# A change to a kernel

A Trainium2 kernel in raw Bass. Each change is traced through the code before it is run; then its result is given, and at the end why.

## The inputs

From the reference program:

~~~python
kernel_name = 'mk_adaln_attn_ffn_d1_seqx_r8_e46ab3'
~~~

The reference program's inputs, by name, type and shape:

~~~text
x: float32 [32, 32, 512]
itok_B_0_15: int32 [32]
L0_cond_weights: float32 [16, 32, 32]
L0_attn_wq: float32 [512, 4096]
L0_attn_wk: float32 [512, 1024]
L0_attn_wv: float32 [512, 1024]
L0_attn_wo: float32 [4096, 512]
L0_cond2_weights: float32 [16, 32, 32]
L0_ffn_qweight: float32 [512, 512]
L0_ffn_weight_scale: float32 []
L0_ffn_bias: float32 [512]
~~~

## The kernel

This version passes the check below. Parts that the changes do not touch are left out, as marked.

~~~python
from contextlib import ExitStack
import numpy as np
import concourse.bass as bass
from concourse import mybir
F32 = mybir.dt.float32
F32R = mybir.dt.float32r
BF16 = mybir.dt.bfloat16
I32 = mybir.dt.int32
ALU = mybir.AluOpType
ACT = mybir.ActivationFunctionType
AX_X = mybir.AxisListType.X
P = 128
BATCH, T, HID = 32, 32, 512
HEADS, KV, HD = 32, 8, 128
CONDS = 16
REP = HEADS // KV
ROWS = BATCH * T
TILES = ROWS // P
BPT = P // T
KC = HID // P
HALF = ROWS // 2
TPU = TILES // 2
BPU = HALF // T
ITEMS = 1 + REP
SCALE = 1.0 / float(np.sqrt(HD))
MASKED = -1.0e30
FP8_MAX = 448.0
SHIFT = float(2 ** 20)
KEPT, BY_PE = 3, (2, 5)
BY_DVE = (0, 1, 3, 4, 6, 7)
DIVIDED = (1, 2, 5, 3, 4, 6, 7)
CLIPPED = (0, 1, 2, 5, 3, 4, 6, 7)
STORE_ORDER = (0, 1, 3, 2, 4, 6, 5, 7)
LEAST = 1.5 * 2.0 ** 14
C_SVAL, C_CSEL, C_BLOCK, C_COS, C_SIN, C_IDENT, C_TRI = 0, 4, 36, 40, 72, 104, 232
C_FIRST = C_COS
C_WIDTH = C_TRI + T
V_LATE = 7
V_SLOTS = 6
V_BEFORE = (9, 11, 15, 16)
BIAS_ROWS = 33
SOFT_STEPS = 7
PRODUCTS = 7
SUMS = 7
SUM_PRODUCT = (2, 3, 4, 5, 5, 6, 7)
ITEM_SUM = (3, 5, 6, 7)
def constant_table():
    theta, factor, hi_ff, lo_ff, orig_max = 500000.0, 8.0, 4.0, 1.0, 1024
    inv = 1.0 / theta ** (np.arange(0, HD, 2, dtype=np.float64) / HD)
    wavelen = 2.0 * np.pi / inv
    low_wl, high_wl = orig_max / lo_ff, orig_max / hi_ff
# ... lines 52 to 57 left out
    sign = np.where(np.arange(HD) < HD // 2, -1.0, 1.0).astype(np.float32)
    part = np.arange(P)
    table = np.zeros((P, C_WIDTH), np.float32)
    table[:, C_COS:C_COS + T] = np.cos(emb).T
    table[:, C_SIN:C_SIN + T] = np.sin(emb).T * sign[:, None]
    table[:, C_SVAL:C_SVAL + 4] = (P // T) * np.arange(4)[None, :] + part[:, None] // T
    table[:, C_CSEL:C_CSEL + T] = part[:, None] % T == np.arange(T)[None, :]
    table[:, C_BLOCK:C_BLOCK + 4] = part[:, None] // T == np.arange(4)[None, :]
    table[:, C_IDENT:C_IDENT + P] = np.eye(P)
    table[:, C_TRI:C_TRI + T] = np.where(np.arange(T)[None, :] > part[:, None] % T, MASKED, 0.0)
    return table
def build(nc, x, itok, conds, wq, wk, wv, wo, qweight, w_scale, bias, consts, v_mem, out):
    with ExitStack() as ctx:
        def sb(name, shape, dt=F32, area=ctx):
            return area.enter_context(nc.sbuf_tensor(name, shape, dt))
        def sem(name):
            return ctx.enter_context(nc.semaphore(name))
        cst = sb("cst", [P, C_WIDTH])
        ident_bf = sb("ident_bf", [P, P], BF16)
        xacc = sb("xacc", [P, TILES, HID])
        wbd2 = sb("wbd2", [P, TILES, BPT, T])
        wsc = sb("wsc", [P, 1])
# ... lines 80 to 117 left out
                wo_hi = sb("wo_hi", [P, REP, HID], F32R, steady)
                wo_lo = sb("wo_lo", [P, REP, HID], F32R, steady)
# ... lines 120 to 127 left out
        y_kept = sb("y_kept", [P, TPU, HID])
# ... lines 129 to 133 left out
        bank = [ctx.enter_context(nc.psum_tensor(f"bank{i}", [P, 512], F32)) for i in range(8)]
# ... lines 135 to 147 left out
        f_ps = [spare_ps, a_ps, bank[6], bank[7], b_ps, c_ps, d_ps, e_ps]
# ... lines 149 to 169 left out
        y_mm, y_copied, y_amax, tail_mm, tail_vec = (sem(n) for n in ("y_mm", "y_copied", "y_amax", "tail_mm", "tail_vec"))
# ... lines 171 to 173 left out
        f_mm, f_amax, f_kept, f_step, f_div_done, f_clip, result = (
            sem(n) for n in ("f_mm", "f_amax", "f_kept", "f_step", "f_div_done", "f_clip", "result"))
# ... lines 176 to 186 left out
        ident = cst[:, C_IDENT:C_IDENT + P]
# ... lines 188 to 216 left out
        def left_part(h, i):
            a11, a12 = raw_q[:, h, 0:2, 0:HD], raw_q[:, h, 2:4, 0:HD]
            a22 = raw_q[:, h, 2:4, HD:2 * HD]
            return (a11, w_sum[:, 1], w_sum[:, 2], a12, w_sum[:, 0], a22, w_sum[:, 3])[i]
        def item_out(h, k):
            return k_rot[:, h, :] if k == 0 else q_rot[:, item_row[k - 1], 2 * h + item_head[k - 1], :]
        def unit_of(g, h):
            return (g - 2, 1) if h == 0 else (g - 1, 0)
        late = [range(V_BEFORE[n], V_BEFORE[n + 1]) for n in range(3)]
        block = ctx.enter_context(nc.Block())
        @block.sync
        def _(sp):
# ... lines 229 to 231 left out
            for t in range(0, TILES, 2):
                sp.dma_start(xacc[:, t:t + 2, :], x_rows[t:t + 2].rearrange("t p h -> p t h")).then_inc(dma_x[t // 2], 16)
                if t == 2:
                    sp.dma_start(wv_raw[0], wv_v[:, :, 0:512]).then_inc(dma_wv[0], 16)
# ... lines 236 to 240 left out
            def store_values(i):
                n, t = divmod(i, TILES)
                sp.wait_ge(v_copied, i + 1)
                sp.dma_start(v_mem[t, :, n * 512:(n + 1) * 512], v_slot[i % V_SLOTS]).then_inc(dma_v[i % V_SLOTS], 16)
            def load_pair(g, h):
                sp.dma_start(raw_q[:, h], wq_v[:, :, bass.ds((2 * g + h) * 2 * HD, 2 * HD)]).then_inc(dma_q[h], 16)
            def load_values(g, r):
                sp.dma_start(v_st[r][:], v_rows[:, r * TPU:(r + 1) * TPU, bass.ds(g * HD, HD)]).then_inc(dma_vst[r], 16)
# ... lines 249 to 260 left out
            def half(g, h, last):
                n = 2 * g + h
                if not (isinstance(g, int) and g == KV - 1):
                    sp.wait_ge(wq_lo_done, PRODUCTS * (n + 1))
                    load_pair(g + 1, h)
                    if h == 0:
                        sp.wait_ge(wk_lo_done, g + 1)
                        sp.dma_start(raw_k[:], wk_v[:, :, bass.ds((g + 1) * HD, HD)]).then_inc(dma_k, 16)
                if h == 0 and not (isinstance(g, int) and g < 2):
                    sp.wait_ge(wo_lo_done, (g - 1) * REP)
                    sp.dma_start(raw_o[:], wo_v[:, bass.ds((g - 1) * REP, REP), :]).then_inc(dma_o, 16)
                if not (isinstance(g, int) and n < 2):
                    if not (isinstance(g, int) and n < 4):
                        sp.wait_ge(pv_mm, BPT * (n - 3))
                    load_values(g - 1, h)
            half(0, 0, None)
            for i in late[0]:
                store_values(i)
            half(0, 1, None)
            for i in late[1]:
                store_values(i)
            for i in range(V_SLOTS):
                sp.wait_ge(dma_v[i], 16 * len(range(i, V_BEFORE[2], V_SLOTS)))
            half(1, 0, None)
            for i in late[2]:
                store_values(i)
            for i in late[2]:
                sp.wait_ge(dma_v[i % V_SLOTS], 16 * (i // V_SLOTS + 1))
            half(1, 1, (0, 0))
# ... lines 290 to 300 left out
            for r in range(2):
                sp.wait_ge(pv_mm, BPT * (2 * (KV - 2) + r + 1))
                load_values(KV - 1, r)
            for t in STORE_ORDER:
                if t in BY_PE:
                    sp.wait_ge(act_result, BY_PE.index(t) + 1)
                else:
                    sp.wait_ge(result, BY_DVE.index(t) + 1)
                sp.dma_start(out_rows[t], xacc[:, t, :]).then_inc(dma_out, 16)
            sp.wait_ge(dma_out, 16 * TILES)
        @block.gpsimd
        def _(pool):
            def sum_weights(g, h):
                n = 2 * g + h
                pool.wait_ge(dma_q[h], 16 * (g + 1))
                if isinstance(g, int) and n == 0:
                    pool.wait_ge(sel_mm, TILES // 2)
                else:
                    pool.wait_ge(wq_lo_done, PRODUCTS * n)
                a11, a12 = raw_q[:, h, 0:2, 0:HD], raw_q[:, h, 2:4, 0:HD]
                a21, a22 = raw_q[:, h, 0:2, HD:2 * HD], raw_q[:, h, 2:4, HD:2 * HD]
                pool.tensor_tensor(w_sum[:, 0], a21, a22, ALU.add).then_inc(w_summed, 1)
                pool.tensor_tensor(w_sum[:, 2], a11, a21, ALU.subtract).then_inc(w_summed, 1)
                pool.wait_ge(w_summed, 4 * n + 1)
                pool.tensor_tensor(w_sum[:, 1], w_sum[:, 0], a11, ALU.subtract).then_inc(w_summed, 1)
                pool.wait_ge(w_summed, 4 * n + 3)
                pool.tensor_tensor(w_sum[:, 3], a12, w_sum[:, 1], ALU.subtract).then_inc(w_summed, 1)
            def q_low(g, h, i):
                n = PRODUCTS * (2 * g + h) + i
                pool.wait_ge(wq_hi_done, n + 1)
                pool.tensor_tensor(wq_lo[:, i], left_part(h, i), wq_hi[:, i].bitcast(F32), ALU.subtract).then_inc(wq_lo_done, 1)
            def k_low(g):
                pool.wait_ge(wk_hi_done, g + 1)
                pool.tensor_tensor(wk_lo[:], raw_k[:], wk_hi[:].bitcast(F32), ALU.subtract).then_inc(wk_lo_done, 1)
            def wo_low(g, h, lo):
                pool.wait_ge(wo_hi_done, g * REP + h + 1)
                hi = wo7_hi if lo is wo7_lo else wo_hi
                pool.tensor_tensor(lo[:, h, :], raw_o[:, h, :], hi[:, h, :].bitcast(F32), ALU.subtract).then_inc(wo_lo_done, 1)
            def rope_add(g, h, k):
                n = 5 * (2 * g + h) + k
                pool.wait_ge(rope_mul, n + 1)
                pool.tensor_tensor(item_out(h, k), item_out(h, k), q_swap[(h + k) % 2][:], ALU.add).then_inc(rope_done, 1)
            for c in range(KC):
                pool.wait_ge(wv_hi_done, c + 1)
                pool.tensor_tensor(wo_lo[:, c, :], raw_o[:, c, :], wo_hi[:, c, :].bitcast(F32), ALU.subtract).then_inc(wv_lo_done, 1)
            for c in range(KC):
                pool.wait_ge(wv_hi_done, KC + c + 1)
                pool.tensor_tensor(o_lo[:, c, :], wv_raw[1][:, c, :], o_hi[:, c, :].bitcast(F32), ALU.subtract).then_inc(wv_lo_done, 1)
            sum_weights(0, 0)
            for i in range(PRODUCTS):
                q_low(0, 0, i)
            k_low(0)
            def half(g, h, split_wo=None):
                follow = (g, 1) if h == 0 else (g + 1, 0)
                more = not (isinstance(g, int) and g == KV - 1 and h == 1)
                if more:
                    sum_weights(*follow)
                if split_wo is not None:
                    wo_low(split_wo, 0, wo_lo)
                    wo_low(split_wo, 1, wo_lo)
                rope_add(g, h, 0)
                if split_wo is not None:
                    wo_low(split_wo, 2, wo_lo)
                    wo_low(split_wo, 3, wo_lo)
                if more:
                    for i in range(4):
                        q_low(*follow, i)
                for k in range(1, 5):
                    rope_add(g, h, k)
                if more:
                    if h == 1:
                        k_low(g + 1)
                    for i in range(4, PRODUCTS):
                        q_low(*follow, i)
            half(0, 0)
            half(0, 1, split_wo=0)
            half(1, 0)
            half(1, 1)
            with pool.Fori(2, KV - 1) as g:
                half(g, 0)
                half(g, 1, split_wo=g - 1)
            half(KV - 1, 0)
            half(KV - 1, 1, split_wo=KV - 2)
            for head in range(REP):
                wo_low(KV - 1, head, wo7_lo)
        @block.scalar
        def _(act):
            def h_high(t):
                act.wait_ge(h_mm, t + 1)
                act.activation(hT_hi[:, :, t * P:(t + 1) * P], h_ps[t % 3][:].rearrange("p (c r) -> p c r", c=KC), ACT.Copy)
            def h_keep(t):
                act.activation(h_full[:, :, t * P:(t + 1) * P], h_ps[t % 3][:].rearrange("p (c r) -> p c r", c=KC),
                               ACT.Copy).then_inc(h_kept, 1)
            def wv_high(c):
                n = c // KC
                act.wait_ge(dma_wv[n], 16)
                act.activation(wv_hi[n][:, c % KC, :], wv_raw[n][:, c % KC, :], ACT.Copy).then_inc(wv_hi_done, 1)
            def t_high(i):
                act.wait_ge(t_full_done, i + 1)
                slot = (0, 2, 1, 3)[i]
                act.activation(t_hi[:, slot], t_full[:, slot], ACT.Copy).then_inc(t_hi_done, 1)
# ... lines 402 to 416 left out
            def q_high(g, h, i):
                n = 2 * g + h
                if i in (0, 3, 5):
                    act.wait_ge(dma_q[h], 16 * (g + 1))
                else:
                    act.wait_ge(w_summed, 4 * n + (0, 3, 2, 0, 1, 0, 4)[i])
                if not (isinstance(g, int) and n == 0):
                    act.wait_ge(prod_mm, PRODUCTS * (n - 1) + i + 1)
                act.activation(wq_hi[:, i], left_part(h, i), ACT.Copy).then_inc(wq_hi_done, 1)
            def k_high(g):
                act.wait_ge(dma_k, 16 * (g + 1))
                if not (isinstance(g, int) and g == 0):
                    act.wait_ge(key_mm, 2 * g)
                act.activation(wk_hi[:], raw_k[:], ACT.Copy).then_inc(wk_hi_done, 1)
            def wo_high(g, hi, heads=range(REP)):
                act.wait_ge(dma_o, 16 * (g + 1))
                if isinstance(g, int) and g == 0:
                    act.wait_ge(v_mm, TILES)
                elif hi is wo7_hi:
                    act.wait_ge(scores_mm, 2 * KV)
                else:
                    act.wait_ge(wo_mm, 2 * TPU * g)
                for head in heads:
                    act.activation(hi[:, head, :], raw_o[:, head, :], ACT.Copy).then_inc(wo_hi_done, 1)
            def swap(g, h, k):
                n = 5 * (2 * g + h) + k
                if isinstance(g, int) and n == 0:
                    act.wait_ge(t_lo_done, 4)
                if k == 0:
                    act.wait_ge(key_mm, 2 * g + h + 1)
                else:
                    act.wait_ge(sum_done, SUMS * (2 * g + h) + ITEM_SUM[k - 1])
                if not (isinstance(g, int) and n < 2):
                    act.wait_ge(rope_done, n - 1)
                ps, dst = item_ps[k], q_swap[(h + k) % 2]
                act.activation(dst[0:P // 2, :], ps[P // 2:P, :], ACT.Copy)
                act.activation(dst[P // 2:P, :], ps[0:P // 2, :], ACT.Copy).then_inc(swap_done, 1)
            def keep_first(g, h):
                act.wait_ge(prod_mm, PRODUCTS * (2 * g + h) + 1)
                act.activation(first_p[:], one_ps[:], ACT.Copy).then_inc(first_kept, 1)
            def exponent(g, r):
                u = 2 * g + r
                act.wait_ge(soft_step, SOFT_STEPS * u + 3)
                if isinstance(g, int) and u == 0:
                    act.wait_ge(dma_v[0], 16 * len(range(0, 2 * TILES, V_SLOTS)))
                act.activation(s_exp[:], s_nat[r][:], ACT.Exp, scale=SCALE).then_inc(exp_done, 1)
            def o_high(g, r, b, ps=o_ps, hi=o_hi):
                u = 2 * g + r
                act.wait_ge(pv_mm, BPT * u + b + 1)
                act.activation(by_batch(hi, b), by_tile(ps[b]), ACT.Copy).then_inc(o_hi_done, 1)
            q_high(0, 0, 0)
            for t in range(6, TILES):
                h_high(t)
                h_keep(t)
            for i in range(1, PRODUCTS):
                q_high(0, 0, i)
            k_high(0)
            for i in range(4):
                t_high(i)
            act.wait_ge(dma_const, 32)
            act.activation(ident_bf[:], ident, ACT.Copy).then_inc(const_done, 1)
            def half(g, h, last=None, soft=None, split_wo=None):
                follow = (g, 1) if h == 0 else (g + 1, 0)
                more = not (isinstance(g, int) and g == KV - 1 and h == 1)
                if split_wo is not None:
                    wo_high(split_wo, wo_hi, range(0, 2))
                swap(g, h, 0)
                if last is not None:
                    for b in range(BPT):
                        o_high(*last, b)
                keep_first(g, h)
                if split_wo is not None:
                    wo_high(split_wo, wo_hi, range(2, 4))
                if soft is not None:
                    exponent(*soft)
                if more:
                    for i in range(4):
                        q_high(*follow, i)
                swap(g, h, 1)
                swap(g, h, 2)
                if more:
                    q_high(*follow, 4)
                swap(g, h, 3)
                if more:
                    q_high(*follow, 5)
                swap(g, h, 4)
                if more:
                    q_high(*follow, 6)
                    if h == 1:
                        k_high(g + 1)
            half(0, 0)
            half(0, 1, split_wo=0)
            half(1, 0, soft=(0, 0))
            half(1, 1, last=(0, 0), soft=(0, 1))
            with act.Fori(2, KV - 1) as g:
                half(g, 0, last=(g - 2, 1), soft=(g - 1, 0))
                half(g, 1, last=(g - 1, 0), soft=(g - 1, 1), split_wo=g - 1)
            half(KV - 1, 0, last=(KV - 3, 1), soft=(KV - 2, 0))
            half(KV - 1, 1, last=(KV - 2, 0), soft=(KV - 2, 1), split_wo=KV - 2)
            for b in range(BPT):
                o_high(KV - 2, 1, b, o2_ps, o2_hi)
            wo_high(KV - 1, wo7_hi)
            exponent(KV - 1, 0)
            def scale_w8(c):
                act.wait_ge(dma_ffn, 16)
                if c >= 2:
                    act.wait_ge(w8_step, 2 * (c - 1))
                act.activation(tmp_scaled[c % 2], raw_w8[:, c, :], ACT.Abs, scale=SHIFT).then_inc(w8_scaled, 1)
            scale_w8(0)
            scale_w8(1)
            act.wait_ge(wo_mm, TPU * (2 * KV - 3))
            for b in range(BPT):
                o_high(KV - 1, 0, b, o2_ps)
            exponent(KV - 1, 1)
            scale_w8(2)
            scale_w8(3)
            def y_copy(t):
                act.wait_ge(y_mm, t + 1)
                act.activation(y_t(t), y_ps[t][:], ACT.Copy).then_inc(y_copied, 1)
# ... lines 536 to 543 left out
                for i in range(2):
                    dst = wT[:, 2 * i:2 * (i + 1), 2 * n * P:2 * (n + 1) * P].rearrange("p c (a o) -> p a c o", a=2)
                    act.activation(dst, src[:, :, 2 * i:2 * (i + 1), :], ACT.Copy).then_inc(wT_done, 1)
            for t in range(TILES):
                if t == 0:
                    act.wait_ge(tail_vec, 5)
                else:
                    act.activation(y_div(t), y_t(t), ACT.Copy, scale=col[:, 1:2]).then_inc(y_div_done, 1)
                act.activation(y_exp(t), y_t(t), ACT.Abs, scale=col[:, 2:3]).then_inc(y_exp_done, 1)
                if t == 1:
                    act.wait_ge(bias_done, 1)
                    act.activation(bias_parts, bias_sc, ACT.Copy).then_inc(bias_hi_done, 1)
            for t in range(KEPT):
                act.wait_ge(f_amax, t + 1)
                act.activation(f_keep(t), f_ps[t][:], ACT.Copy).then_inc(f_kept, 1)
            act.wait_ge(tail_vec, 8)
            act.activation(scaled_ident, ident, ACT.Copy, scale=col[:, 7:8]).then_inc(ident_scaled, 1)
            act.wait_ge(tail_vec, 9)
            for t in DIVIDED:
                act.activation(f_div(t), f_keep(t) if t < KEPT else f_ps[t][:], ACT.Copy,
                               scale=col[:, 9:10]).then_inc(f_div_done, 1)
            for n, t in enumerate(BY_PE):
                act.wait_ge(pe_sum, n + 1)
                act.activation(xacc[:, t, :], f_ps[n + 1][:], ACT.Copy).then_inc(act_result, 1)
        @block.tensor
        def _(pe):
            def raise_clock(count):
                for _ in range(count):
                    pe.matmul(bank[7][:], warm[:, 0:P], warm[:], start=True, stop=True)
            pe.wait_ge(warm_done, 1)
            raise_clock(11)
            def select(i):
                pe.wait_ge(sel_lhs, i + 1)
                if i == 0:
                    pe.wait_ge(dma_cond_w, 16)
                for part in range(2):
                    for k in range(4):
                        mm = pe.matmul(sel_ps[i][:, part * 64:(part + 1) * 64], selectors[:, i, k, part * BPT:(part + 1) * BPT, :],
                                       wcond[:, k, :], start=(k == 0), stop=(k == 3))
                mm.then_inc(sel_mm, 1)
            def mix(t):
                pe.wait_ge(wbd_done, t // 2 + 1)
                pe.wait_ge(dma_x[t // 2], 16)
                if t >= 3:
                    pe.wait_ge(h_lo_done, t - 2)
                for c in range(KC):
                    mm = pe.matmul(h_ps[t % 3][:, c * P:(c + 1) * P], xacc[:, t, c * P:(c + 1) * P],
                                   wbd1[:, t, :, :], start=True, stop=True)
                mm.then_inc(h_mm, 1)
            def values(i):
                n, t = divmod(i, TILES)
                hi, lo = wv_hi[n], wv_lo[n]
                if n == 1 and t == 0:
                    pe.wait_ge(wv_lo_done, 2 * KC)
                if i == 0:
                    pe.wait_ge(wbd2_done, TILES // 2)
                pe.wait_ge(h_lo_done, t + 1)
                if i >= 2:
                    pe.wait_ge(v_copied, i - 1)
                rows = slice(t * P, (t + 1) * P)
                for c in range(KC):
                    if i == 0:
                        pe.wait_ge(wv_lo_done, c + 1)
                    pe.matmul(v_ps[i % 2][:], hT_hi[:, c, rows], hi[:, c, :], start=(c == 0), stop=False)
                    pe.matmul(v_ps[i % 2][:], hT_hi[:, c, rows], lo[:, c, :], start=False, stop=False)
                    mm = pe.matmul(v_ps[i % 2][:], hT_lo[:, c, rows], hi[:, c, :], start=False, stop=(c == KC - 1))
                mm.then_inc(v_mm, 1)
            select(0)
# ... lines 612 to 628 left out
            def three_pass(dst, pairs):
                n = len(pairs)
                for i, ((l_hi, l_lo), (r_hi, r_lo)) in enumerate(pairs):
                    pe.matmul(dst, l_hi, r_hi, start=(i == 0), stop=False)
                    pe.matmul(dst, l_hi, r_lo, start=False, stop=False)
                    mm = pe.matmul(dst, l_lo, r_hi, start=False, stop=(i == n - 1))
                return mm
            def product(g, h, i):
                pe.wait_ge(wq_lo_done, PRODUCTS * (2 * g + h) + i + 1)
                r_hi, r_lo = right[i]
                three_pass(product_ps[i][:], [((wq_hi[:, i, c, :], wq_lo[:, i, c, :]), (r_hi[:, c, :], r_lo[:, c, :]))
                                              for c in range(2)]).then_inc(prod_mm, 1)
            def pair(g, h, last):
                n = 2 * g + h
                if isinstance(g, int) and n < 4:
                    pe.wait_ge(v_copied, V_BEFORE[n])
                else:
# ... lines 646 to 668 left out
            def key(g, h):
                pe.wait_ge(wk_lo_done, g + 1)
                if isinstance(g, int) and 2 * g + h == 0:
                    pe.wait_ge(h_kept, TILES)
                    pe.wait_ge(h_lo_done, TILES)
                else:
                    pe.wait_ge(rope_cos, 5 * (2 * g + h) - 4)
                    if h == 0:
                        pe.wait_ge(s_turned, 2 * g)
                three_pass(k_ps[:], [((wk_hi[:, c, :], wk_lo[:, c, :]), (hT_hi[:, c, half_rows[h]], hT_lo[:, c, half_rows[h]]))
                                     for c in range(KC)]).then_inc(key_mm, 1)
            def scores(g, r):
                if r == 0:
                    pe.wait_ge(rope_done, 5 * (2 * g + 2))
                for j in range(TPU):
                    for b in range(BPT):
                        cols = slice((j * BPT + b) * T, (j * BPT + b + 1) * T)
                        mm = pe.matmul(s_ps[r][T * b:T * (b + 1), j * P:(j + 1) * P], k_rot[:, r, cols], q_rot[:, r, :, cols],
                                       start=True, stop=True)
                mm.then_inc(scores_mm, 1)
            def attend(g, r, ps=o_ps):
                u = 2 * g + r
                pe.wait_ge(dma_vst[r], 16 * (g + 1))
                pe.wait_ge(soft_step, SOFT_STEPS * (u + 1))
                for j in range(TPU):
                    for b in range(BPT):
                        own = slice(T * b, T * (b + 1))
                        mm = pe.matmul(ps[b][:, j * P:(j + 1) * P], v_st[r][own, j, :], p_tr[own, j * REP:(j + 1) * REP, :],
                                       start=True, stop=True)
                        if j == TPU - 1:
                            mm.then_inc(pv_mm, 1)
            def project_out(g, r, j, left=(o_hi, o_lo), weights=(wo_hi, wo_lo)):
                n = TPU * (2 * g + r) + j
                if j == 0:
                    pe.wait_ge(wo_lo_done, REP * (g + 1))
                    pe.wait_ge(o_lo_done, BPT * (2 * g + r + 1))
                if isinstance(g, int) and n < 2:
                    pe.wait_ge(v_copied, 2 * TILES)
                else:
                    pe.wait_ge(acc_done, n - 1)
                three_pass(w_ps[j % 2][:],
                           [((left[0][:, j, h * P:(h + 1) * P], left[1][:, j, h * P:(h + 1) * P]),
                             (weights[0][:, h, :], weights[1][:, h, :])) for h in range(REP)]).then_inc(wo_mm, 1)
            def half(g, h, last=None, fill=(), fill_last=()):
                n = 2 * g + h
                key(g, h)
                if last is not None:
                    pe.wait_ge(rope_cos, 5 * n)
                    attend(*last)
                pair(g, h, last)
                if last is not None or fill:
                    pe.wait_ge(first_kept, n + 1)
                for i in fill:
                    values(i)
                if last is not None:
                    project_out(*last, 0)
                    project_out(*last, 1)
                    project_out(*last, 2)
                if h == 1:
                    scores(g, 0)
                    scores(g, 1)
                for i in fill_last:
                    values(i)
                if last is not None and not (isinstance(g, int) and n == 2 * KV - 1):
                    project_out(*last, 3)
            half(0, 0, fill=late[0])
            half(0, 1, fill=late[1][:3], fill_last=late[1][3:])
            half(1, 0, fill=late[2])
            half(1, 1, last=(0, 0))
            with pe.Fori(2, KV - 1) as g:
# ... lines 739 to 742 left out
            def mix2(t):
                pe.wait_ge(acc_done, TPU * 2 * (KV - 1) + t + 1)
                if t in (2, 3):
                    pe.wait_ge(y_copied, t - 1)
                for c in range(KC):
                    mm = pe.matmul(y_ps[t][:, c * P:(c + 1) * P], xacc[:, t, c * P:(c + 1) * P],
                                   wbd2[:, t, :, :], start=True, stop=True)
                mm.then_inc(y_mm, 1)
            def turn_w8():
                pe.wait_ge(w8_step, 2 * KC)
                pe.wait_ge(const_done, 1)
                pe.wait_ge(y_copied, TPU)
                pe.wait_ge(y_amax, TPU)
                for c in range(KC):
                    dst = wT_ps[c // 2][:].bitcast(BF16)
                    for d in range(KC):
                        mm = pe.transpose(dst[:, (c % 2) * 512 + d * P:(c % 2) * 512 + (d + 1) * P],
                                          w8[:, c, d * P:(d + 1) * P], ident_bf[:])
                    if c % 2:
                        mm.then_inc(wT_mm, 1)
# ... lines 763 to 770 left out
            for j in range(3):
                project_out(KV - 1, 0, j, weights=wo7)
            pe.wait_ge(o_lo_done, BPT * (2 * KV - 1))
            attend(KV - 1, 1, o2_ps)
            project_out(KV - 1, 0, 3, weights=wo7)
            mix2(0)
            mix2(1)
# ... lines 778 to 788 left out
            def spread_max(n):
                ps = w_ps[1] if n == 0 else f_ps[0]
                pe.wait_ge(tail_vec, 5 * n + 1)
                pe.matmul(ps[:, 0:P], col[:, 4 * n:4 * n + 1].broadcast_to([P, P]), ident,
                          start=True, stop=True).then_inc(tail_mm, 1)
            def hold_clock(dst, count):
                for _ in range(count):
                    pe.matmul(dst, w8[:, 0, 0:P], w8[:, 0, :], start=True, stop=True)
            hold_clock(w_ps[0][:], 3)
            spread_max(0)
            hold_clock(w_ps[0][:], 15)
            for t in range(TILES):
                if t == 0:
                    pe.wait_ge(wT_done, KC)
                    pe.wait_ge(y8_done, 1)
                    for c in range(KC):
                        pe.matmul(f_ps[t][:], y8[:, t, c * P:(c + 1) * P], wT[:, c, :], start=(c == 0), stop=False)
                    pe.wait_ge(bias_done, 2)
                    pe.matmul(f_ps[t][:], ones_r[:], bias_parts, start=False, stop=True).then_inc(f_mm, 1)
                else:
                    pe.wait_ge(y_exp_done, t + 1)
                    hold_clock(f_ps[t][:], 1)
                    pe.matmul(f_ps[t][:], ones_r[:], bias_parts, start=True, stop=False)
                    pe.wait_ge(y8_done, t + 1)
                    for c in range(KC):
                        mm = pe.matmul(f_ps[t][:], y8[:, t, c * P:(c + 1) * P], wT[:, c, :], start=False,
                                       stop=(c == KC - 1))
                    mm.then_inc(f_mm, 1)
            for n, t in enumerate(BY_PE):
                pe.wait_ge(f_kept, n + 2)
                for c in range(KC - n):
                    part = slice(c * P, (c + 1) * P)
                    pe.matmul(f_ps[n + 1][:, part], ident, xacc[:, t, part], start=(c == 0), stop=False)
            spread_max(1)
            last = slice((KC - 1) * P, KC * P)
            pe.matmul(f_ps[2][:, last], ident, xacc[:, BY_PE[1], last], start=False, stop=False)
            pe.wait_ge(ident_scaled, 1)
            for n, t in enumerate(BY_PE):
                pe.wait_ge(f_clip, CLIPPED.index(t) + 1)
                for c in range(KC):
                    part = slice(c * P, (c + 1) * P)
                    mm = pe.matmul(f_ps[n + 1][:, part], scaled_ident, f_div(t)[:, part], start=False, stop=(c == KC - 1))
                mm.then_inc(pe_sum, 1)
        @block.vector
        def _(dve):
            dve.memset(warm[:], 1.0).then_inc(warm_done, 1)
            dve.memset(ones_r[:].bitcast(F32), 0.0).then_inc(ones_zeroed, 1)
            dve.wait_ge(ones_zeroed, 1)
            dve.memset(ones_r[0:1, :].bitcast(F32), 1.0)
            dve.memset(ones_r[BIAS_ROWS - 1:BIAS_ROWS, :].bitcast(F32), 1.0)
            dve.wait_ge(dma_cond, 32)
            dve.tensor_copy(tok_f[:], tok_i[:]).then_inc(tok_step, 1)
            dve.wait_ge(tok_step, 1)
            dve.tensor_tensor(tok_eq[:], tok_f[:].unsqueeze(1).broadcast_to([P, 4, BATCH]),
# ... lines 843 to 845 left out
            def select_pair(i):
                eq_b = tok_eq[:, :, 2 * i * BPT:2 * (i + 1) * BPT].unsqueeze(3).broadcast_to([P, 4, 2 * BPT, T])
                dve.tensor_tensor(selectors[:, i], eq_b, csel_b, ALU.mult).then_inc(sel_lhs, 1)
            def spread_blocks(i, w):
                src = sel_ps[i][:, 0:2 * 64].rearrange("p (t w d) -> p t w d", w=2, d=T)[:, :, w, :]
                dst = (wbd1 if w == 0 else wbd2)[:, 2 * i:2 * i + 2]
                return dve.tensor_tensor(dst, src.unsqueeze(2).broadcast_to([P, 2, BPT, T]), block_b, ALU.mult)
            def spread_first(i):
                dve.wait_ge(sel_mm, i + 1)
                spread_blocks(i, 0).then_inc(wbd_done, 1)
            def h_low(t):
                dve.wait_ge(h_kept, t + 1)
                cols = slice(t * P, (t + 1) * P)
                dve.tensor_tensor(hT_lo[:, :, cols], h_ps[t % 3][:].rearrange("p (c r) -> p c r", c=KC),
                                  hT_hi[:, :, cols].bitcast(F32), ALU.subtract).then_inc(h_lo_done, 1)
            def v_copy(i):
                dve.wait_ge(v_mm, i + 1)
                if i >= V_SLOTS:
                    dve.wait_ge(dma_v[i % V_SLOTS], 16 * (i // V_SLOTS))
                dve.tensor_copy(v_slot[i % V_SLOTS], v_ps[i % 2][:]).then_inc(v_copied, 1)
            def t_sum(i):
                r0, r1 = half_rows
                if i == 0:
                    dve.wait_ge(h_kept, TILES)
                elif i >= 2:
                    dve.wait_ge(t_full_done, (0, 0, 1, 3)[i])
                slot = (0, 2, 1, 3)[i]
                a, b = ((h_full[:, 0:2, r1], h_full[:, 0:2, r0]), (h_full[:, 2:4, r1], h_full[:, 0:2, r1]),
                        (h_full[:, 2:4, r1], t_full[:, 0]), (t_full[:, 1], h_full[:, 2:4, r0]))[i]
                dve.tensor_tensor(t_full[:, slot], a, b, ALU.subtract).then_inc(t_full_done, 1)
            def t_low(i):
                dve.wait_ge(t_hi_done, i + 1)
                slot = (0, 2, 1, 3)[i]
                dve.tensor_tensor(t_lo[:, slot], t_full[:, slot], t_hi[:, slot].bitcast(F32), ALU.subtract).then_inc(t_lo_done, 1)
# ... lines 880 to 913 left out
            t_low(3)
            def block_sum(g, h, step):
                n = 2 * g + h
                dve.wait_ge(prod_mm, PRODUCTS * n + SUM_PRODUCT[step])
                if step == 0:
                    dve.wait_ge(first_kept, n + 1)
                    op = dve.tensor_tensor(second_u[:], b_ps[:], first_p[:], ALU.add)
                elif step == 1:
                    dve.wait_ge(sum_done, SUMS * n + 1)
                    op = dve.tensor_tensor(third_u[:], c_ps[:], second_u[:], ALU.add)
                elif step == 2:
                    op = dve.tensor_tensor(d_ps[:], d_ps[:], first_p[:], ALU.add)
                elif step == 3:
                    dve.wait_ge(sum_done, SUMS * n + 2)
                    op = dve.tensor_tensor(second_u[:], b_ps[:], second_u[:], ALU.add)
                elif step == 4:
                    op = dve.tensor_tensor(b_ps[:], b_ps[:], third_u[:], ALU.add)
                elif step == 5:
                    op = dve.tensor_tensor(c_ps[:], third_u[:], c_ps[:], ALU.subtract)
                elif step == 6:
                    dve.wait_ge(sum_done, SUMS * n + 4)
                    op = dve.tensor_tensor(e_ps[:], e_ps[:], second_u[:], ALU.add)
                op.then_inc(sum_done, 1)
            def rope(g, h, k):
                n = 5 * (2 * g + h) + k
                b = (h + k) % 2
                dve.wait_ge(swap_done, n + 1)
                if not (isinstance(g, int) and g == 0):
                    dve.wait_ge(scores_mm, 2 * g)
                dve.tensor_tensor(by_t(item_out(h, k)), by_t(item_ps[k][:]), cos_b, ALU.mult).then_inc(rope_cos, 1)
                dve.tensor_tensor(by_t(q_swap[b][:]), by_t(q_swap[b][:]), sin_b, ALU.mult).then_inc(rope_mul, 1)
            def turn_scores(g, r):
                dve.wait_ge(scores_mm, 2 * g + r + 1)
                if not (isinstance(g, int) and g == 0):
                    dve.wait_ge(soft_step, SOFT_STEPS * (2 * g + r - 1))
                dve.transpose(flat(s_nat[r]), s_ps[r][:]).then_inc(s_turned, 1)
            def soft(g, r, step):
                u = 2 * g + r
                nat = s_nat[r]
                if step == 0:
                    dve.wait_ge(s_turned, u + 1)
                elif step != 3:
                    dve.wait_ge(soft_step, SOFT_STEPS * u + step)
                if step == 0:
                    op = dve.tensor_tensor(nat[:], nat[:], mask_b, ALU.add)
                elif step == 1:
                    op = dve.tensor_reduce(s_max[:], nat[:], AX_X, ALU.max)
                elif step == 2:
                    op = dve.tensor_tensor(nat[:], nat[:], s_max[:].unsqueeze(2).broadcast_to([P, TPU * REP, T]),
                                           ALU.subtract)
                elif step == 3:
                    dve.wait_ge(exp_done, u + 1)
                    op = dve.tensor_reduce(s_sum[:], s_exp[:], AX_X, ALU.add)
                elif step == 4:
                    op = dve.reciprocal(s_rec[:], s_sum[:])
                elif step == 5:
                    op = dve.tensor_tensor(nat[:], s_exp[:], s_rec[:].unsqueeze(2).broadcast_to([P, TPU * REP, T]),
                                           ALU.mult)
                elif step == 6:
                    if isinstance(g, int) and u == 0:
                        dve.wait_ge(dma_v[1], 16 * len(range(1, 2 * TILES, V_SLOTS)))
                    else:
                        dve.wait_ge(pv_mm, BPT * u)
                    op = dve.transpose(flat(p_tr), flat(nat))
                op.then_inc(soft_step, 1)
            def o_low(g, r, b, ps=o_ps, hi=o_hi, lo=o_lo):
                u = 2 * g + r
                dve.wait_ge(o_hi_done, BPT * u + b + 1)
                dve.tensor_tensor(by_batch(lo, b), by_tile(ps[b]), by_batch(hi, b).bitcast(F32),
                                  ALU.subtract).then_inc(o_lo_done, 1)
            def accumulate(g, r, j):
                n = TPU * (2 * g + r) + j
                tile = r * TPU + j
                dve.wait_ge(wo_mm, n + 1)
                dve.tensor_tensor(xacc[:, tile, :], xacc[:, tile, :], w_ps[j % 2][:], ALU.add).then_inc(acc_done, 1)
            def half(g, h, last=None, weights=None, fill=(), fill_last=()):
                def soft_part(*steps):
                    if weights is not None:
                        for step in steps:
                            soft(*weights, step)
                def add_out(j):
                    if last is not None:
                        accumulate(*last, j)
                soft_part(0, 1, 2)
                rope(g, h, 0)
                if last is not None:
                    for b in range(BPT):
                        o_low(*last, b)
                block_sum(g, h, 0)
                block_sum(g, h, 1)
                block_sum(g, h, 2)
                soft_part(3)
                block_sum(g, h, 3)
                soft_part(4)
                block_sum(g, h, 4)
                rope(g, h, 1)
                block_sum(g, h, 5)
                rope(g, h, 2)
                block_sum(g, h, 6)
                rope(g, h, 3)
                add_out(0)
                for i in fill[0:1]:
                    v_copy(i)
                rope(g, h, 4)
                soft_part(5)
                for i in fill[1:]:
                    v_copy(i)
                add_out(1)
                soft_part(6)
                add_out(2)
                if h == 1:
                    turn_scores(g, 0)
                    turn_scores(g, 1)
                for i in fill_last:
                    v_copy(i)
                if not (isinstance(g, int) and 2 * g + h == 2 * KV - 1):
                    add_out(3)
            dve.wait_ge(dma_const, 32)
            half(0, 0, fill=late[0])
            half(0, 1, fill=late[1][:3], fill_last=late[1][3:])
            half(1, 0, weights=(0, 0), fill=late[2])
            half(1, 1, last=(0, 0), weights=(0, 1))
            with dve.Fori(2, KV - 1) as g:
                half(g, 0, last=(g - 2, 1), weights=(g - 1, 0))
                half(g, 1, last=(g - 1, 0), weights=(g - 1, 1))
            half(KV - 1, 0, last=(KV - 3, 1), weights=(KV - 2, 0))
            half(KV - 1, 1, last=(KV - 2, 0), weights=(KV - 2, 1))
            def round_w8(c):
                dve.wait_ge(w8_scaled, c + 1)
                scaled, plain = tmp_scaled[c % 2], raw_w8[:, c, :]
                if c > 0:
                    dve.wait_ge(w8_step, 2 * c)
                dve.scalar_tensor_tensor(out=tmp_sum, in0=scaled, scalar=LEAST, in1=plain, op0=ALU.max,
                                         op1=ALU.add).then_inc(w8_step, 1)
                dve.wait_ge(w8_step, 2 * c + 1)
                dve.scalar_tensor_tensor(out=w8[:, c, :], in0=scaled, scalar=LEAST, in1=tmp_sum, op0=ALU.max,
                                         op1=ALU.subtract).then_inc(w8_step, 1)
            def y_largest(t):
                dve.wait_ge(y_mm if t >= TPU else y_copied, t + 1)
                dve.tensor_reduce(y_max[:, t:t + 1], y_t(t), AX_X, ALU.max,
                                  apply_absolute_value=True).then_inc(y_amax, 1)
            for b in range(BPT):
                o_low(KV - 2, 1, b, o2_ps, o2_hi, o2_lo)
            accumulate(KV - 2, 0, 3)
            for step in range(3):
                soft(KV - 1, 0, step)
            accumulate(KV - 2, 1, 0)
            for step in range(3, SOFT_STEPS):
                soft(KV - 1, 0, step)
            accumulate(KV - 2, 1, 1)
            round_w8(0)
# ... lines 1065 to 1067 left out
            accumulate(KV - 2, 1, 3)
            for step in range(3):
                soft(KV - 1, 1, step)
            round_w8(1)
            accumulate(KV - 1, 0, 0)
            for step in range(3, SOFT_STEPS):
                soft(KV - 1, 1, step)
            accumulate(KV - 1, 0, 1)
            accumulate(KV - 1, 0, 2)
# ... lines 1077 to 1093 left out
            def spread_largest(n, per_tile, ready):
                ps = w_ps[1] if n == 0 else f_ps[0]
                dve.wait_ge(ready, TILES)
                dve.tensor_reduce(col[:, 4 * n:4 * n + 1], per_tile[:], AX_X, ALU.max).then_inc(tail_vec, 1)
                dve.wait_ge(tail_mm, n + 1)
                dve.tensor_reduce(col[:, 4 * n:4 * n + 1], ps[:, 0:P], AX_X, ALU.max).then_inc(tail_vec, 1)
                dve.wait_ge(tail_vec, 5 * n + 2)
                return col[:, 4 * n:4 * n + 1]
# ... lines 1102 to 1107 left out
            def f_largest(t):
                dve.wait_ge(f_mm, t + 1)
                dve.tensor_reduce(f_max[:, t:t + 1], f_ps[t][:], AX_X, ALU.max,
                                  apply_absolute_value=True).then_inc(f_amax, 1)
            dve.tensor_scalar(y_div(0), y_t(0), col[:, 1:2], None, ALU.mult).then_inc(bias_step, 1)
# ... lines 1113 to 1115 left out
            for t in range(TILES):
# ... lines 1117 to 1129 left out
                elif t == 1:
                    dve.tensor_scalar(col[:, 5:6], col[:, 8:9], 1.0 / FP8_MAX, None, ALU.mult).then_inc(bias_step, 1)
                    dve.wait_ge(bias_hi_done, 1)
                    low = slice(BIAS_ROWS - 1, BIAS_ROWS)
                    dve.tensor_tensor(bias_parts[low], bias_sc[low], bias_parts[low].bitcast(F32),
                                      ALU.subtract).then_inc(bias_done, 1)
# ... lines 1136 to 1143 left out
            dve.tensor_scalar(col[:, 7:8], amax, col[:, 5:6], 1e-12 / FP8_MAX, ALU.mult, ALU.max).then_inc(tail_vec, 1)
            dve.wait_ge(tail_vec, 8)
            dve.reciprocal(col[:, 6:7], col[:, 7:8]).then_inc(f_step, 1)
            dve.wait_ge(f_step, 1)
            dve.tensor_scalar(col[:, 9:10], col[:, 6:7], col[:, 8:9], None, ALU.mult).then_inc(tail_vec, 1)
            def clip(t):
                n = DIVIDED.index(t) + 1
                dve.wait_ge(f_div_done, n)
                dve.tensor_scalar(f_div(t), f_div(t), FP8_MAX, -FP8_MAX, ALU.min, ALU.max).then_inc(f_clip, 1)
            def add_back(t):
                dve.wait_ge(f_clip, CLIPPED.index(t) + 1)
                dve.scalar_tensor_tensor(out=xacc[:, t, :], in0=f_div(t), scalar=col[:, 7:8], in1=xacc[:, t, :],
                                         op0=ALU.mult, op1=ALU.add).then_inc(result, 1)
            dve.wait_ge(f_kept, 1)
            dve.wait_ge(tail_vec, 9)
            dve.tensor_scalar(f_div(0), f_keep(0), col[:, 9:10], FP8_MAX, ALU.mult, ALU.min).then_inc(f_step, 1)
            dve.wait_ge(f_step, 2)
            dve.tensor_scalar(f_div(0), f_div(0), -FP8_MAX, None, ALU.max).then_inc(f_clip, 1)
            clip(1)
            clip(2)
            add_back(0)
            clip(5)
            add_back(1)
            clip(3)
            clip(4)
            add_back(3)
            clip(6)
            add_back(4)
            clip(7)
            add_back(6)
            add_back(7)
_INS = ["x", "itok_B_0_15", "conditions", "L0_attn_wq", "L0_attn_wk", "L0_attn_wv", "L0_attn_wo",
        "L0_ffn_qweight", "L0_ffn_weight_scale", "L0_ffn_bias"]
def kernel(**inputs):
    import concourse.bacc as bacc
    from concourse.bass_utils import run_bass_kernel_spmd
    nc = bacc.Bacc("TRN2", target_bir_lowering=False, num_devices=1)
    arrays, args = {}, []
    both = np.concatenate([inputs["L0_cond_weights"], inputs["L0_cond2_weights"]], axis=2)
    inputs["conditions"] = both.reshape(CONDS * T, 2 * T)
    for name in _INS:
        a = np.ascontiguousarray(inputs[name])
        if a.ndim == 0:
            a = a.reshape(1)
        arrays[f"in_{name}"] = a
    arrays["in_constants"] = constant_table()
    for name, a in arrays.items():
        args.append(nc.dram_tensor(name, a.shape, mybir.dt.from_np(a.dtype), kind="ExternalInput").ap())
    v_mem = nc.dram_tensor("values_0", (TILES, P, KV * HD), F32, kind="Internal").ap()
    out = nc.dram_tensor("out_0", (BATCH, T, HID), F32, kind="ExternalOutput").ap()
# ... lines 1194 to 1197 left out
~~~

## The check

Each version is built for the chip and then run in the instruction-level simulator with its race detector on. The run must end, and the outputs must be finite and agree with the reference within bounds. A version can fail by a data race, a semaphore race, a deadlock, NaN or inf, wrong values, a read of memory that it has not written, or a refusal by the build. The simulator fills memory that was never written with NaN and refuses most reads of bytes that still belong to an earlier tile.

## Change 1, to the kernel above

~~~diff
--- before.py
+++ after.py
@@ -26,11 +26,11 @@
 MASKED = -1.0e30
 FP8_MAX = 448.0
 SHIFT = float(2 ** 20)
-KEPT, BY_PE = 3, (2, 5)
-BY_DVE = (0, 1, 3, 4, 6, 7)
-DIVIDED = (1, 2, 5, 3, 4, 6, 7)
-CLIPPED = (0, 1, 2, 5, 3, 4, 6, 7)
-STORE_ORDER = (0, 1, 3, 2, 4, 6, 5, 7)
+KEPT, BY_PE = 4, (2, 4, 6)
+BY_DVE = (0, 1, 3, 5, 7)
+DIVIDED = (2, 1, 4, 3, 6, 5, 7)
+CLIPPED = (0, 2, 1, 4, 3, 6, 5, 7)
+STORE_ORDER = (0, 1, 3, 2, 4, 5, 6, 7)
 LEAST = 1.5 * 2.0 ** 14
 C_SVAL, C_CSEL, C_BLOCK, C_COS, C_SIN, C_IDENT, C_TRI = 0, 4, 36, 40, 72, 104, 232
 C_FIRST = C_COS
@@ -350,11 +350,14 @@
             for i in range(PRODUCTS):
                 q_low(0, 0, i)
             k_low(0)
-            def half(g, h, split_wo=None):
+            def half(g, h, split_wo=None, split_all=None):
                 follow = (g, 1) if h == 0 else (g + 1, 0)
                 more = not (isinstance(g, int) and g == KV - 1 and h == 1)
                 if more:
                     sum_weights(*follow)
+                if split_all is not None:
+                    for head in range(REP):
+                        wo_low(split_all, head, wo_lo)
                 if split_wo is not None:
                     wo_low(split_wo, 0, wo_lo)
                     wo_low(split_wo, 1, wo_lo)
@@ -373,8 +376,8 @@
                     for i in range(4, PRODUCTS):
                         q_low(*follow, i)
             half(0, 0)
-            half(0, 1, split_wo=0)
-            half(1, 0)
+            half(0, 1)
+            half(1, 0, split_all=0)
             half(1, 1)
             with pool.Fori(2, KV - 1) as g:
                 half(g, 0)
@@ -475,9 +478,12 @@
                 t_high(i)
             act.wait_ge(dma_const, 32)
             act.activation(ident_bf[:], ident, ACT.Copy).then_inc(const_done, 1)
-            def half(g, h, last=None, soft=None, split_wo=None):
+            def half(g, h, last=None, soft=None, split_wo=None, split_all=None):
                 follow = (g, 1) if h == 0 else (g + 1, 0)
                 more = not (isinstance(g, int) and g == KV - 1 and h == 1)
+                if split_all is not None:
+                    wo_high(split_all, wo_hi)
+                    exponent(*soft)
                 if split_wo is not None:
                     wo_high(split_wo, wo_hi, range(0, 2))
                 swap(g, h, 0)
@@ -487,7 +493,7 @@
                 keep_first(g, h)
                 if split_wo is not None:
                     wo_high(split_wo, wo_hi, range(2, 4))
-                if soft is not None:
+                if soft is not None and split_all is None:
                     exponent(*soft)
                 if more:
                     for i in range(4):
@@ -505,8 +511,8 @@
                     if h == 1:
                         k_high(g + 1)
             half(0, 0)
-            half(0, 1, split_wo=0)
-            half(1, 0, soft=(0, 0))
+            half(0, 1)
+            half(1, 0, soft=(0, 0), split_all=0)
             half(1, 1, last=(0, 0), soft=(0, 1))
             with act.Fori(2, KV - 1) as g:
                 half(g, 0, last=(g - 2, 1), soft=(g - 1, 0))
@@ -814,14 +820,15 @@
                         mm = pe.matmul(f_ps[t][:], y8[:, t, c * P:(c + 1) * P], wT[:, c, :], start=False,
                                        stop=(c == KC - 1))
                     mm.then_inc(f_mm, 1)
-            for n, t in enumerate(BY_PE):
+            def place_old(n):
                 pe.wait_ge(f_kept, n + 2)
-                for c in range(KC - n):
+                for c in range(KC):
                     part = slice(c * P, (c + 1) * P)
-                    pe.matmul(f_ps[n + 1][:, part], ident, xacc[:, t, part], start=(c == 0), stop=False)
+                    pe.matmul(f_ps[n + 1][:, part], ident, xacc[:, BY_PE[n], part], start=(c == 0), stop=False)
+            place_old(0)
             spread_max(1)
-            last = slice((KC - 1) * P, KC * P)
-            pe.matmul(f_ps[2][:, last], ident, xacc[:, BY_PE[1], last], start=False, stop=False)
+            place_old(1)
+            place_old(2)
             pe.wait_ge(ident_scaled, 1)
             for n, t in enumerate(BY_PE):
                 pe.wait_ge(f_clip, CLIPPED.index(t) + 1)
@@ -986,7 +993,7 @@
                 tile = r * TPU + j
                 dve.wait_ge(wo_mm, n + 1)
                 dve.tensor_tensor(xacc[:, tile, :], xacc[:, tile, :], w_ps[j % 2][:], ALU.add).then_inc(acc_done, 1)
-            def half(g, h, last=None, weights=None, fill=(), fill_last=()):
+            def half(g, h, last=None, weights=None, fill=(), fill_last=(), soft_first=None):
                 def soft_part(*steps):
                     if weights is not None:
                         for step in steps:
@@ -1024,14 +1031,20 @@
                 if h == 1:
                     turn_scores(g, 0)
                     turn_scores(g, 1)
+                if soft_first is not None:
+                    for step in range(3):
+                        soft(*soft_first, step)
                 for i in fill_last:
                     v_copy(i)
                 if not (isinstance(g, int) and 2 * g + h == 2 * KV - 1):
                     add_out(3)
+                if soft_first is not None:
+                    for step in range(3, SOFT_STEPS):
+                        soft(*soft_first, step)
             dve.wait_ge(dma_const, 32)
             half(0, 0, fill=late[0])
-            half(0, 1, fill=late[1][:3], fill_last=late[1][3:])
-            half(1, 0, weights=(0, 0), fill=late[2])
+            half(0, 1, fill=late[1][:3], fill_last=late[1][3:], soft_first=(0, 0))
+            half(1, 0, fill=late[2])
             half(1, 1, last=(0, 0), weights=(0, 1))
             with dve.Fori(2, KV - 1) as g:
                 half(g, 0, last=(g - 2, 1), weights=(g - 1, 0))
@@ -1159,18 +1172,17 @@
             dve.tensor_scalar(f_div(0), f_keep(0), col[:, 9:10], FP8_MAX, ALU.mult, ALU.min).then_inc(f_step, 1)
             dve.wait_ge(f_step, 2)
             dve.tensor_scalar(f_div(0), f_div(0), -FP8_MAX, None, ALU.max).then_inc(f_clip, 1)
+            clip(2)
             clip(1)
-            clip(2)
             add_back(0)
-            clip(5)
+            clip(4)
             add_back(1)
             clip(3)
-            clip(4)
+            clip(6)
             add_back(3)
-            clip(6)
-            add_back(4)
+            clip(5)
+            add_back(5)
             clip(7)
-            add_back(6)
             add_back(7)
 _INS = ["x", "itok_B_0_15", "conditions", "L0_attn_wq", "L0_attn_wk", "L0_attn_wv", "L0_attn_wo",
         "L0_ffn_qweight", "L0_ffn_weight_scale", "L0_ffn_bias"]
~~~

### Trace

1. The hunks, in the diff's order.
   - Constants: KEPT 3→4, BY_PE three tiles, BY_DVE five, new DIVIDED, CLIPPED, STORE_ORDER. They touch f_keep, f_ps[1..3], f_kept, f_clip, result and act_result.
   - Pool `half`: `split_all` runs four `wo_low` after `sum_weights`; the group 0 split moves from half(0,1) to half(1,0).
   - Scalar `half`: `split_all` puts `wo_high(0)` and `exponent(0,0)` at the head of half(1,0).
   - Tensor: `place_old(n)`; only n = 0 comes before `spread_max(1)`, n = 1 and 2 after.
   - Vector `half`: `soft_first=(0,0)` runs seven soft steps at the end of half(0,1).
   - Vector tail: new clip and add_back order.

2. Do the tail counts agree? Scalar divides 2,1,4,3,6,5,7, with f_div_done 1..7. Vector clips 0,2,1,4,3,6,5,7, which is CLIPPED, and `clip(t)` waits `DIVIDED.index(t) + 1`. Tensor waits f_clip 2, 4, 6 for tiles 2, 4, 6. `add_back(3)` needs f_clip 5, and six clips precede it; `add_back(5)` needs 7, and seven precede it. Results come as 0,1,3,5,7 = BY_DVE. Stores 2, 4, 6 wait act_result 1, 2, 3. These all meet.

3. Is bank reuse safe for the third tile? `place_old(2)` writes f_ps[3] = bank[7] after `pe.wait_ge(f_kept, 4)`. KEPT = 4 gives exactly four increments. The copy of tile 3 follows `act.wait_ge(f_amax, 4)`, so both Vector's reduction and Scalar's copy have left the bank. DIVIDED now takes tile 3 from f_keep(3), since 3 < KEPT. Tiles 4 and 6 still come from f_ps[4] and f_ps[6], which no place_old writes. Closed for PSUM.

4. Is accumulation right? Each place_old has start only at c == 0. By the Trainium skill's PSUM page, that clears the bank's bits, so columns of c = 1..3 overwrite, and the later scaled_ident matmuls with `start=False` add. For n = 1 the formerly separate last part is now inside the loop. The product is old x plus scale times f_div, as before. Tensor's place_old reads of xacc[:, 4] and [:, 6] precede the pe_sum that releases Scalar's write.

5. Does the moved output-weight split close? Scalar half(1,0): `wo_high(0)` waits dma_o 16 and v_mm 8, then raises wo_hi_done 1..4. Pool half(1,0) first does sum_weights(1,1), whose waits are dma_q[1] 32 and wq_lo_done 21, the latter raised by Pool's own half(0,1). `wo_low(0, head)` then waits wo_hi_done 1..4. wo_lo_done reaches 4, which `project_out(0,0,0)` needs in half(1,1), and sync's loop at g = 2 waits (2-1)*4 = 4. Loop trips g = 2..6 still split g-1 = 1..5. The first raw_o load is in left-out sync lines; the move only delays its reader.

6. Can the early softmax deadlock? Vector half(0,1) copies 11, 12, 13, turns both scores, does soft steps 0-2, copies 14, then step 3 waits exp_done 1. Scalar's `exponent(0,0)` waits soft_step 3 and dma_v[0] 16*3 = 48, that is, stores 0, 6, 12. Sync's store 12 needs v_copied 13, met before the soft steps. Sync's half(0,1) before it needs wq_lo_done 14, from Pool's half(0,0). Scalar reaches half(1,0) after swaps and q_high whose producers all precede Vector's step 3. No cycle there.

7. Step 6 of soft waits dma_v[1] 48, stores 1, 7, 13; store 13 needs v_copied 14, already met. Tensor's pair(1,0) needs v_copied 15, given by `v_copy(14)` before step 3. v_copy(15) uses slot 3, outside slots 0 and 1 that these waits guard. `exponent(0,1)` waits soft_step 10, after all seven steps of u = 0, so s_exp is not overwritten early. Attend(0,0) waits soft_step 7. Closed on printed lines.

8. Which waits went with the old tensor block? It waited f_kept 2 and then f_kept 3 before `spread_max(1)`. Now only f_kept 2 precedes it. Who leaned on the third count?

9. Scalar writes f_keep(t) with `act.activation(f_keep(t), f_ps[t][:], ACT.Copy).then_inc(f_kept, 1)` and later reads it in `act.activation(f_div(t), f_keep(t) ...)`. Scalar never waits on f_kept itself. Its waits in between are tail_vec 8 and 9. Before the change the chain was f_keep(2) → f_kept 3 → Tensor → spread_max(1) → tail_mm 2 → Vector → tail_vec 8 → Scalar, covering all three kept tiles.

10. After the change the same chain starts from f_kept 2, covering f_keep(0) and f_keep(1) only. Tensor waits f_kept 3 and 4 in place_old(1) and (2), after spread_max has been issued; tail_mm 2 can be raised without them. Vector's own `dve.wait_ge(f_kept, 1)` covers tile 0, and tail_vec 9 is raised before it anyway. f_amax is raised by Vector's read of PSUM, so it says nothing about Scalar's write landing.

11. The reads: DIVIDED begins with tile 2, so f_div(2) reads f_keep(2) first, and the fourth division reads f_keep(3). Both are Scalar reads of Scalar writes, ordered only by issue. Is that enough? The Trainium skill's VectorE page records that the drain does not make a same-engine read after write safe on Vector, and reports a stale ScalarE accumulator output read as the next op's scale. It does not state the plain large-tile ScalarE copy case. Scalar's queue being strict FIFO gives start order, not landing.

12. Do the printed lines treat such pairs as needing a wait? Vector waits `f_step` between its two f_div(0) steps, `ones_zeroed` between memsets, and `w8_step` around tmp_sum; Pool waits `w_summed` before reading its own w_sum. On Scalar, y_t written by y_copy is read by y_exp only after y_copied → y_amax → tail_vec. So the kernel covers each such pair traced, and f_keep(2), f_keep(3) are uncovered. Vector lines just before tail_vec 8 are left out; a wait on f_kept there is not shown, and the later `dve.wait_ge(f_kept, 1)` would be redundant with one.

13. Weighing: counts, banks and the moved softmax close. The remaining fault is the unsynchronised f_keep(2) and f_keep(3) write then read on Scalar, that of f_keep(2) formerly ordered through f_kept 3 before spread_max(1). Values would likely be right in issue order, so the race detector should meet it first. The doubt is whether the detector counts Scalar's own program order as ordering. The forecast is a data race on the kept tiles.

Verdict before the run: it fails with a data race (chance of passing: 35 in 100).

### Result

The version failed with a data race.

~~~text
RaceCondition: Single-core race (core 0)
READ(y_kept) without proper synchronization with prior op WRITE(y_kept) which is Activation instruction #468, but this READ is only synchronized with Activation instructions through #467.
Prior Instruction I-1355 : ACT Activation wait:S[f_amax]>=3 out=[dt.float32@y_kept_set+1024:[[2048, 128], [1, 512]]] in=[dt.float32@bank6_set:[[512, 128], [1, 512]], 0, 1, 0] func=ActivationFunctionType.Copy  update:S[f_kept]++1
Current Instruction I-1361 : ACT Activation wait:S[tail_vec]>=9 out=[dt.float32@raw_q_set+1024:[[2048, 128], [1, 512]]] in=[dt.float32@y_kept_set+1024:[[2048, 128], [1, 512]], 0, dt.float32@col_set+9:[[12, 128], [1, 1]], 0] func=ActivationFunctionType.Copy  update:S[f_div_done]++1
~~~

## Trying a fix

Step 11 found it: I-1361 is the division of tile 2, reading `f_keep(2)` at `y_kept_set+1024`, and I-1355 is the copy that writes it. #467 is the copy of tile 1, where `f_kept` 2 ends. A Scalar wait for `KEPT` also covers tile 3.

~~~diff
--- before.py
+++ after.py
@@ -566,4 +566,5 @@
             act.activation(scaled_ident, ident, ACT.Copy, scale=col[:, 7:8]).then_inc(ident_scaled, 1)
             act.wait_ge(tail_vec, 9)
+            act.wait_ge(f_kept, KEPT)
             for t in DIVIDED:
                 act.activation(f_div(t), f_keep(t) if t < KEPT else f_ps[t][:], ACT.Copy,
~~~

All four `f_kept` increments come from Scalar copies issued before the new wait, so the wait can be met and orders every kept tile that Scalar divides before its division. `spread_max(1)` keeps its early place and no count changes. The remaining risk is a fault later in the reordered tail that this race hid, perhaps in the placement of `f_div` in left-out lines; the printed counts and bank uses all meet, so passing is likely. Chance of passing: 88 in 100.

The patched version passed the check.

The pass confirms that Scalar's wait for `f_kept` 4 orders both exposed reads; the patched version was not run on a chip. This cures the fault and keeps `place_old(1)` and `place_old(2)` after `spread_max(1)`. The division of tile 2 needs only `f_kept` 3; the count of 4 is what the division of tile 3 needs. The forecast's worry about left-out `f_div` placement did not show.

## Why change 1 failed

By the message, a Scalar read needs proper synchronization (a wait or an explicit drain) after Scalar's earlier write, even on one engine. In the parent, the count of 3 before `spread_max(1)` returned through tail_mm and tail_vec and covered all three kept tiles. The run does not show whether a chip would read stale data here. The Trainium skill's VectorE page reports stale reads for consecutive Vector operations and for a Scalar accumulator output used as the next operation's scale; here the copy of tile 3 and the write of `scaled_ident` stand between the copy of tile 2 and its division.

The trace in hindsight. Steps 8 and 10, and the chain in step 9, hold and decided it. Step 9's list of waits is incomplete: it leaves out f_amax 4, between the copy of tile 2 and its division; step 10 says why f_amax does not order that write. Recounted: f_clip waits 2, 4, 6; dma_v counts 48 and 48; soft_step 10 for `exponent(0,1)`; wq_lo_done 21. Step 12 rested on left-out Vector lines before tail_vec 8, and the message settles that no f_kept wait there covers tile 2. Step 13's doubt, whether the detector takes Scalar's own program order as ordering, is settled: it does not. The second exposed read, f_keep(3), is covered in the patched version by the count of 4. That version's pass also bears out, in the simulator, the closing of the moved softmax and weight split.

To carry over. When a wait on one engine is moved past an instruction whose result goes on to another engine, list which pairs of accesses, including write-then-read pairs on one engine, were ordered only through that trip, and recount the semaphore value the trip now carries.
